# A change to a kernel

A Trainium2 kernel in Tile. Each change is traced through the code before it is run; then its result is given, and at the end why.

## The kernel

This version passes the check below.

~~~python
from contextlib import ExitStack
import concourse.bass as bass
import concourse.tile as tile
from concourse import mybir
from concourse.bass import ds
from concourse.masks import make_identity
from concourse._compat import with_exitstack
F32 = mybir.dt.float32
BF16 = mybir.dt.bfloat16
I32 = mybir.dt.int32
AF = mybir.ActivationFunctionType
ALU = mybir.AluOpType
ENG = mybir.EngineType
PSUM = bass.MemoryType.PSUM
DRAM = bass.MemoryType.DRAM
P = 128
C = 4
H = P // C
PAIR = 7
VIS = PAIR // 2 + 2
CHUNKS = 10
EPS = 1e-5
LEAD = 0x40000000
FAR = 1.0e6
def sort_plan(width):
    full = 1
    while full < width:
        full *= 2
    blocks = width // P
    def signs(a, n, s):
        if n == P:
            return {a // P: s} if a < width else {}
        h = n // 2
        if a + h >= width:
            return signs(a, h, s)
        return {**signs(a, h, -s), **signs(a + h, h, s)}
    block_sign = signs(0, full, 1)
    merges = []
    k = 8
    while (1 << (k - 7)) <= full:
        half = 1 << (k - 8)
        neg, keep = [], []
        for a in range(0, width, 2 * half):
            both = a + half < width
            (neg if both else keep).append((a, min(half, width - a)))
            if both:
                keep.append((a + half, min(half, width - a - half)))
        steps = []
        d = half
        while d >= 1:
            pairs, rest = [], []
            for a in range(0, width, 2 * d):
                n = max(0, min(d, width - a - d))
                if n:
                    pairs.append((a, a + d, n))
                if n < d and a + n < width:
                    rest.append((a + n, min(d - n, width - a - n)))
            steps.append((d, pairs, rest))
            d //= 2
        merges.append((k, half, neg, keep, steps))
        k += 1
    return blocks, block_sign, merges
def merged(ranges):
    out = []
    for a, n in ranges:
        if out:
            s, step, c, m = out[-1]
            if m == n and (c == 1 or a == s + step * c):
                out[-1] = (s, a - s if c == 1 else step, c + 1, m)
                continue
        out.append((a, 0, 1, n))
    return out
def view(t, r):
    a, step, c, n = r
    dims = [list(t.ap[0])] + ([[step, c]] if c > 1 else []) + [[1, n]]
    return bass.AP(tensor=t.tensor, offset=t.offset + a, ap=dims)
@with_exitstack
def kernel_body(
    ctx: ExitStack,
    tc: tile.TileContext,
    x: bass.AP,
    src: bass.AP,
    dst: bass.AP,
    w_l: bass.AP,
    b_l: bass.AP,
    w_r: bass.AP,
    w_self: bass.AP,
    b_self: bass.AP,
    w_neigh: bass.AP,
    b_neigh: bass.AP,
    gamma: bass.AP,
    beta: bass.AP,
    out: bass.AP,
):
    nc = tc.nc
    N, D = x.shape
    E = src.shape[0]
    NK = D // P
    NB = (N + P - 1) // P
    BITS = N.bit_length()
    NONE = (1 << BITS) - 1
    M = (E + P - 1) // P
    W = (M + P - 1) // P * P
    NW = (2 * M + PAIR - 1) // PAIR
    Q = (NW + 2 * C - 1) // (2 * C) * 2
    NP = N + P
    ctx.enter_context(tc.manual_schedule())
    const = ctx.enter_context(tc.tile_pool(name="const", bufs=1))
    dram = ctx.enter_context(tc.tile_pool(name="dram", bufs=1, space=DRAM))
    h_d = dram.tile([NP, D], F32, name="h_d")
    acc_d = dram.tile([NB * P, D + 1], F32, name="acc_d")
    iota = const.tile([P, P], F32, name="iota")
    nc.gpsimd.iota(iota, pattern=[[1, P]], base=0, channel_multiplier=0,
                   allow_small_or_imprecise_dtypes=True)
    ident = const.tile([P, P], F32, name="ident")
    make_identity(nc, ident)
    pidx = const.tile([P, 1], F32, name="pidx")
    nc.gpsimd.iota(pidx, pattern=[[0, 1]], base=0, channel_multiplier=1,
                   allow_small_or_imprecise_dtypes=True)
    slot = const.tile([P, 1], F32, name="slot")
    for c in range(C):
        nc.vector.tensor_scalar(slot[c * H:(c + 1) * H], pidx[c * H:(c + 1) * H], float(-H * c),
                                None, op0=ALU.add)
    ones = const.tile([P, P], F32, name="ones")
    nc.vector.memset(ones, 1.0)
    ones_b = const.tile([P, 1], BF16, name="ones_b")
    nc.vector.memset(ones_b, 1.0)
    eps = const.tile([P, 1], F32, name="eps")
    nc.vector.memset(eps, EPS)
    last, mid = [const.tile([P, P], F32, name=n) for n in ("last", "mid")]
    for t, row in ((last, P - 1), (mid, P // 2 - 1)):
        nc.vector.tensor_scalar(t, ones, pidx, None, op0=ALU.mult)
        nc.vector.tensor_scalar(t, t, float(row), None, op0=ALU.is_equal)
    def row_bcast(v, name):
        t = const.tile([P, D], F32, name=name)
        nc.scalar.dma_start(t, bass.AP(tensor=v.tensor, offset=v.offset, ap=[[0, P], [1, D]]))
        return t
    def load_weights(wa, wb, layer):
        pair = []
        for w, tag in ((wa, "wa"), (wb, "wb")):
            t = const.tile([P, NK, D], F32, name=f"{tag}{layer}")
            nc.scalar.dma_start(t, w.rearrange("(k p) o -> p k o", p=P))
            pair.append(t)
        return pair
    def both(o, a, b, op):
        nc.vector.scalar_tensor_tensor(o, a, 1.0, b, op0=ALU.mult, op1=op)
    blocks, block_sign, merges = sort_plan(W)
    sign0 = const.tile([P, W], F32, name="sign0")
    def make_signs(pool):
        def parity(t, n, name):
            u = pool.tile(list(t.shape), I32, name=name)
            for s in (4, 2, 1):
                nc.vector.tensor_scalar(u, t, s, None, op0=ALU.logical_shift_right)
                nc.vector.tensor_tensor(t, t, u, op=ALU.bitwise_xor)
            nc.vector.tensor_scalar(t, t, 1, None, op0=ALU.bitwise_and)
            f = u.bitcast(F32)
            nc.vector.tensor_copy(f, t)
            if n % 2:
                nc.vector.tensor_scalar(f, f, 2.0, -1.0, op0=ALU.mult, op1=ALU.add)
            else:
                nc.vector.tensor_scalar(f, f, -2.0, 1.0, op0=ALU.mult, op1=ALU.add)
            return f
        col = pool.tile([P, 1], I32, name="col")
        nc.gpsimd.iota(col, pattern=[[0, 1]], base=0, channel_multiplier=1)
        by_col = parity(col, 7, "pc")
        low = pool.tile([P, P], I32, name="low")
        nc.gpsimd.iota(low, pattern=[[1, P]], base=0, channel_multiplier=0)
        nc.vector.tensor_scalar(low, low, 1, None, op0=ALU.logical_shift_right)
        by_low = parity(low, 6, "pl")
        for b in range(blocks):
            nc.vector.tensor_scalar(sign0[:, b * P:(b + 1) * P], by_low, by_col,
                                    float(block_sign[b]), op0=ALU.mult, op1=ALU.mult)
    class Sorter:
        def __init__(self, key, val, layer, pool, ps):
            self.pool, self.ps, self.layer = pool, ps, layer
            self.key, self.val = key, val
            self.cur = None
            self.padded = const.tile([P, 1 + W], F32, name=f"node{layer}")
            self.node = self.padded[:, 1:]
            self.idx = const.tile([P, W], I32, name=f"idx{layer}")
            self.lo = const.tile([P, C * Q + 1], F32, name=f"lo{layer}")
            self.lo_i = const.tile([1, C * Q + 1], I32, name=f"lo_i{layer}")
            self.rel = const.tile([P, Q, VIS, C], F32, name=f"rel{layer}")
            self.flag = const.tile([1, 1], I32, name=f"flag{layer}")
        def fresh(self):
            return self.pool.tile([P, W], F32, name="srt", bufs=2)
        def load(self):
            a = self.pool.tile([P, W], I32, name="key_i")
            b = self.pool.tile([P, W], I32, name="val_i")
            full, rem = E // P, E % P
            for t, v, fill in ((a, self.key, NONE), (b, self.val, 0)):
                nc.vector.memset(t, fill)
                nc.sync.dma_start(t[:, :full], v[:full * P].rearrange("(p c) -> p c", p=P))
                if rem:
                    nc.sync.dma_start(t[:rem, full:full + 1],
                                      v[full * P:].rearrange("(p c) -> p c", c=1))
            nc.vector.tensor_scalar(a, a, BITS, LEAD, op0=ALU.logical_shift_left,
                                    op1=ALU.bitwise_or)
            nc.vector.tensor_tensor(a, a, b, op=ALU.bitwise_or)
            self.cur = self.fresh()
            nc.vector.tensor_tensor(self.cur, a.bitcast(F32), sign0, op=ALU.mult)
        def step(self, d, pairs, rest):
            old, new = self.cur, self.fresh()
            los = merged([(a, n) for a, b, n in pairs])
            his = merged([(b, n) for a, b, n in pairs])
            assert [r[1:] for r in los] == [r[1:] for r in his]
            for lo, hi in zip(los, his):
                A, B, X, Y = view(old, lo), view(old, hi), view(new, lo), view(new, hi)
                both(X, A, B, ALU.min)
                both(Y, A, B, ALU.max)
            for r in merged(rest):
                nc.vector.tensor_copy(view(new, r), view(old, r))
            self.cur = new
        def low_steps(self, k):
            d = 1 << (min(k, 7) - 1)
            while d >= 1:
                yield False, lambda d=d: self.step(
                    d, [(a, a + d, d) for a in range(0, W, 2 * d)], [])
                d //= 2
        def turn(self, neg, keep):
            p = self.ps.tile([P, 2 * D], F32, name="turn")
            for b in range(blocks):
                nc.tensor.transpose(p[:, b * P:(b + 1) * P], self.cur[:, b * P:(b + 1) * P], ident)
            new = self.fresh()
            if neg:
                for (eng, scale), ranges in ((("act", -1.0), neg), (("dve", 1.0), keep)):
                    for r in merged(ranges):
                        if eng == "act":
                            nc.scalar.mul(view(new, r), view(p, r), scale)
                        else:
                            nc.vector.tensor_copy(view(new, r), view(p, r))
            else:
                nc.scalar.copy(new[:, :D], p[:, :D])
                nc.vector.tensor_copy(new[:, D:W], p[:, D:W])
            self.cur = new
        def runs(self):
            yield False, self.load
            for k in range(1, 8):
                yield from self.low_steps(k)
                if k < 7:
                    yield False, lambda k=k: self.flip(k)
            for k, half, neg, keep, steps in merges:
                yield True, lambda neg=neg, keep=keep: self.turn(neg, keep)
                for st in steps:
                    yield False, lambda st=st: self.step(*st)
                yield True, lambda: self.turn(None, None)
                yield from self.low_steps(k)
            def end():
                self.turn(None, None)
                self.unpack()
            yield True, end
        def flip(self, k):
            v = self.cur.rearrange("p (c s) -> p c s", s=2 << k)[:, :, :1 << k]
            nc.vector.tensor_scalar(v, v, -1.0, None, op0=ALU.mult)
        def as_given(self):
            full = M - 1
            ints, f32 = [], []
            for i, (v, fill, skip) in enumerate(((self.key, NONE, 0), (self.val, 0, 0),
                                                 (self.key, NONE, 1))):
                t = self.pool.tile([P, blocks, P], I32, name=("key_i", "val_i", "next_i")[i])
                nc.vector.memset(t[:, full // P:, :], fill)
                eng = nc.sync
                a = full // P
                if a:
                    eng.dma_start(t[:, :a, :], v[skip:skip + a * P * P]
                                  .rearrange("(b p c) -> p b c", p=P, c=P))
                b = full % P
                if b:
                    eng.dma_start(t[:b, a, :], v[skip + a * P * P:skip + full * P]
                                  .rearrange("(p c) -> p c", c=P))
                r = E - full * P - skip
                if r:
                    eng.dma_start(t[b:b + 1, a, :r], v[skip + full * P:E].unsqueeze(0))
                ints.append(t)
                if i < 2:
                    f = self.pool.tile([P, blocks, P], F32, name="srt", bufs=2)
                    nc.vector.tensor_copy(f, t)
                    f32.append(f)
            for f, o in zip(f32, (self.node, self.idx)):
                p = self.ps.tile([P, 2 * D], F32, name="turn")
                for b in range(blocks):
                    nc.tensor.transpose(p[:, b * P:(b + 1) * P], f[:, b, :], ident)
                nc.scalar.copy(o[:, :D], p[:, :D])
                nc.vector.tensor_copy(o[:, D:W], p[:, D:W])
            nxt = ints[2]
            nc.vector.tensor_tensor(nxt, ints[0], nxt, op=ALU.is_gt)
            worst = self.pool.tile([P, 1], F32, name="worst")
            nc.vector.tensor_reduce(worst, nxt.rearrange("p b c -> p (b c)"),
                                    axis=mybir.AxisListType.X, op=ALU.max)
            p = self.ps.tile([P, 2 * D], F32, name="turn")
            nc.tensor.matmul(p[:1, :1], worst, ones[:, :1], start=True, stop=True)
            self.mixed = const.tile([1, 1], I32, name=f"mixed{self.layer}")
            nc.vector.tensor_copy(self.mixed, p[:1, :1])
        def unpack(self):
            k = self.cur.bitcast(I32)
            nc.vector.tensor_scalar(self.idx, k, NONE, None, op0=ALU.bitwise_and)
            n = self.pool.tile([P, W], I32, name="key_i")
            nc.vector.tensor_scalar(n, k, BITS, NONE, op0=ALU.logical_shift_right,
                                    op1=ALU.bitwise_and)
            nc.vector.tensor_copy(self.node, n)
        def place(self):
            lo, pad = self.lo, self.padded
            nc.vector.memset(pad[:, 0:1], float(NONE))
            ends = self.ps.tile([P, 2 * D], F32, name="turn")
            ne, no = (NW + 1) // 2, NW // 2
            half = PAIR // 2 + 1
            for a, sel, off, n in ((0, last, 0, ne), (D // 2, mid, half, no),
                                   (D, last, PAIR - 1, ne - 1), (D + D // 2, last, half - 1, no)):
                nc.tensor.matmul(ends[:, a:a + n], sel, bass.AP(
                    tensor=pad.tensor, offset=pad.offset + off,
                    ap=[list(pad.ap[0]), [PAIR, n]]), start=True, stop=True)
            nc.vector.memset(lo, float(N))
            nc.vector.tensor_copy(view(lo, (0, 2, ne, 1)), ends[:, :ne].unsqueeze(2))
            nc.vector.tensor_copy(view(lo, (1, 2, no, 1)),
                                  ends[:, D // 2:D // 2 + no].unsqueeze(2))
            nc.vector.memset(lo[:, 0:1], 0.0)
            nc.vector.tensor_copy(self.lo_i, lo[:1, :])
            bad = self.pool.tile([1, 2 * NW + C], F32, name="bad")
            nc.vector.memset(bad, 0.0)
            nc.vector.tensor_tensor(bad[:, :NW], lo[:1, 1:NW + 1], lo[:1, :NW], op=ALU.subtract)
            nc.vector.tensor_scalar(bad[:, :NW], bad[:, :NW], float(H), None, op0=ALU.is_gt)
            one = lo[:1, :]
            nc.vector.tensor_tensor(bad[:, NW:NW + ne - 1].unsqueeze(2),
                                    view(one, (2, 2, ne - 1, 1)),
                                    ends[:1, D:D + ne - 1].unsqueeze(2), op=ALU.is_equal)
            nc.vector.tensor_tensor(bad[:, NW + ne - 1:2 * NW - 1].unsqueeze(2),
                                    view(one, (1, 2, no, 1)),
                                    ends[:1, D + D // 2:D + D // 2 + no].unsqueeze(2),
                                    op=ALU.is_equal)
            for i, e in enumerate([Q * c for c in range(1, C)] + [NW]):
                t = bad[:, 2 * NW - 1 + i:2 * NW + i]
                nc.vector.tensor_tensor(t, lo[:1, e:e + 1], lo[:1, e - 2:e - 1], op=ALU.subtract)
                nc.vector.tensor_scalar(t, t, float(H), None, op0=ALU.is_lt)
            nbad = self.pool.tile([1, 1], F32, name="nbad")
            nc.vector.tensor_reduce(nbad, bad, axis=mybir.AxisListType.X, op=ALU.add)
            nc.vector.tensor_copy(self.flag, nbad)
            for c in range(C):
                for i, off in ((0, 0), (1, half)):
                    nodes = bass.AP(tensor=pad.tensor, offset=pad.offset + PAIR * Q // 2 * c + off,
                                    ap=[list(pad.ap[0]), [PAIR, Q // 2], [1, VIS]])
                    rel = self.rel.rearrange("p (q i) v c -> p q i v c", i=2)[:, :, i, :, c]
                    first = view(lo, (c * Q + i, 2, Q // 2, 1))
                    nc.vector.tensor_tensor(rel, nodes, first.to_broadcast([P, Q // 2, VIS]),
                                            op=ALU.subtract)
    def drain(runs):
        for _, trace in runs:
            trace()
    def layer_norm(y, v, nr, work):
        stats = work.tile([P, nc.vector.BN_STATS_DIM], F32, name="stats")
        nc.vector.bn_stats(stats[:nr], v)
        mv = work.tile([P, nc.vector.BN_AGGR_DIM], F32, name="mv")
        nc.vector.bn_aggr(mv[:nr], stats[:nr])
        rstd = work.tile([P, 1], F32, name="rstd")
        nc.scalar.activation(rstd[:nr], mv[:nr, 1:2], AF.Sqrt, bias=eps[:nr])
        nc.vector.reciprocal(rstd[:nr], rstd[:nr])
        nc.vector.tensor_scalar(y, v, mv[:nr, 0:1], rstd[:nr], op0=ALU.subtract, op1=ALU.mult)
    biases = {}
    def finish0(nr, po, own, some, work):
        po = po[:nr]
        nc.vector.scalar_tensor_tensor(po, biases["bl"][:nr], some[:nr], po,
                                       op0=ALU.mult, op1=ALU.add)
        v = work.tile([P, D], F32, name="v", bufs=1)
        both(v[:nr], po, own[:nr], ALU.add)
        y = work.tile([P, D], F32, name="y")
        layer_norm(y[:nr], v[:nr], nr, work)
        return y
    def finish1(nr, po, own, some, work):
        po = po[:nr]
        nc.vector.scalar_tensor_tensor(po, biases["bn"][:nr], some[:nr], po,
                                       op0=ALU.mult, op1=ALU.add)
        both(po, po, biases["bs"][:nr], ALU.add)
        nc.vector.scalar_tensor_tensor(po, po, 0.0, own[:nr], op0=ALU.max, op1=ALU.add)
        layer_norm(po, po, nr, work)
        both(po, po, biases["ga"][:nr], ALU.mult)
        both(po, po, biases["be"][:nr], ALU.add)
        y = work.tile([P, D], F32, name="y")
        both(y[:nr], po, own[:nr], ALU.add)
        layer_norm(y[:nr], y[:nr], nr, work)
        return y
    def inverse(deg, nr, work):
        inv = work.tile([P, 1], F32, name="inv")
        nc.vector.tensor_scalar(inv[:nr], deg, 1.0, None, op0=ALU.max)
        nc.vector.reciprocal(inv[:nr], inv[:nr])
        some = work.tile([P, 1], F32, name="some")
        nc.vector.tensor_scalar(some[:nr], deg, 1.0, None, op0=ALU.min)
        return inv, some
    def transposed(v, nr, name, work, ps):
        p = ps.tile([P, NK, P], F32, name="tp")
        for k in range(NK):
            nc.tensor.transpose(p[:, k, :nr], v[:nr, k * P:(k + 1) * P], ident[:nr, :nr])
        t = work.tile([P, NK, P], F32, name=name)
        nc.scalar.copy(t[:, :, :nr], p[:, :, :nr])
        return t
    def project(po, aT, w, nr, first, end):
        for k in range(NK):
            nc.tensor.matmul(po[:nr], aT[:, k, :nr], w[:, k, :],
                             start=first and k == 0, stop=end and k == NK - 1)
    def grouped(s, table, w_n, w_s, layer, finish, dest, other):
        with tc.tile_pool(name=f"g{layer}", bufs=2) as work, tc.tile_pool(
            name=f"gp{layer}", bufs=1, space=PSUM
        ) as ps:
            chunks, hots, state = {}, {}, {}
            cols = ps.tile([P, H], F32, name="cols")
            nc.vector.tensor_copy(cols, iota[:, :H])
            def windows(g):
                return [c for c in range(C) if c * Q + g < NW]
            def own_tiles(g):
                half = PAIR // 2 + 1
                return range(g // 2 * PAIR + (half if g % 2 else 0),
                             g // 2 * PAIR + (PAIR if g % 2 else half))
            def gather(t, m):
                nc.gpsimd.indirect_dma_start(
                    out=t, out_offset=None, in_=table,
                    in_offset=bass.IndirectOffsetOnAxis(ap=s.idx[:, m:m + 1], axis=0))
            def fetch(g):
                for t in ([-1] if g == 0 else []) + list(own_tiles(g)):
                    rows = work.tile([P, C, D], F32, name="rows", bufs=CHUNKS)
                    chunks[t] = {}
                    for c in windows(g):
                        m = c * (Q // 2 * PAIR) + t
                        if 0 <= m < M:
                            gather(rows[:, c, :], m)
                            chunks[t][c] = rows[:, c, :]
            def visit_tiles(g):
                t = own_tiles(g)
                return range(t.start - 1, t.stop)
            def match(g):
                hot = work.tile([P, VIS * C, H], F32, name="hot")
                n = len(visit_tiles(g)) * C
                both(hot[:, :n], s.rel[:, g].rearrange("p v c -> p (v c)")[:, :n].unsqueeze(2)
                     .to_broadcast([P, n, H]),
                     cols.unsqueeze(1).to_broadcast([P, n, H]), ALU.is_equal)
                hots[g] = hot
            def shrink(g):
                hb = work.tile([P, VIS * C, H], BF16, name="hotb", bufs=1)
                n = len(visit_tiles(g)) * C
                nc.scalar.copy(hb[:, :n], hots[g][:, :n])
                hots[g] = (hots[g], hb)
            def start(w, t):
                return nc.values_load(
                    s.lo_i[:1, w:w + 1], engines=[ENG.SP], min_val=0, max_val=t.shape[0] - H,
                    skip_runtime_bounds_check_because="the windows hold: N - H at most, or N "
                    "in a table of N + 128")
            def slots(g, beyond):
                n = H * len(windows(g))
                r = work.tile([P, 1], F32, name="r")
                for c in windows(g):
                    a, w = H * c, c * Q + g
                    nc.vector.tensor_scalar(r[a:a + H], slot[a:a + H], s.lo[a:a + H, w:w + 1],
                                            None, op0=ALU.add)
                    if beyond:
                        far = work.tile([P, 1], F32, name="far")
                        nc.vector.tensor_scalar(far[a:a + H], r[a:a + H],
                                                s.lo[a:a + H, w + 1:w + 2], FAR,
                                                op0=ALU.is_ge, op1=ALU.mult)
                        both(r[a:a + H], r[a:a + H], far[a:a + H], ALU.add)
                if not beyond:
                    nc.vector.tensor_scalar(r[:n], r[:n], float(N - 1), None, op0=ALU.min)
                i = work.tile([P, 1], I32, name="ri")
                nc.vector.tensor_copy(i[:n], r[:n])
                return i
            def begin(g):
                n = H * len(windows(g))
                own = work.tile([P, D], F32, name="own", bufs=3)
                state[g] = {"nr": n, "own": own}
                if g == (NW - 1) % Q and table.shape[0] < NP:
                    nc.gpsimd.indirect_dma_start(
                        out=own[:n], out_offset=None, in_=table,
                        in_offset=bass.IndirectOffsetOnAxis(ap=slots(g, False)[:n, :1], axis=0))
                    return
                for c in windows(g):
                    nc.sync.dma_start(own[H * c:H * (c + 1)],
                                      table[ds(start(c * Q + g, table), H), :])
            def visits(g, some):
                if "agg" not in state[g]:
                    state[g]["agg"] = ps.tile([P, D], F32, name="agg", bufs=2)
                agg, hot = state[g]["agg"], hots[g][0]
                for v, t in list(enumerate(visit_tiles(g)))[some]:
                    for c in windows(g):
                        ts = [u for u in visit_tiles(g) if c in chunks[u]]
                        if t in ts:
                            nc.tensor.matmul(agg[H * c:H * (c + 1), :], hot[:, C * v + c, :],
                                             chunks[t][c], start=t == ts[0], stop=t == ts[-1])
            def count(g):
                st, hb = state[g], hots[g][1]
                nr = st["nr"]
                deg = ps.tile([P, 1], F32, name="deg")
                n = len(visit_tiles(g))
                for v in range(n):
                    nc.tensor.matmul(deg[:nr],
                                     hb[:, C * v:C * v + nr // H, :].rearrange("p c h -> p (c h)"),
                                     ones_b, start=(v == 0), stop=(v == n - 1))
                st["inv"], st["some"] = inverse(deg[:nr], nr, work)
            def average(g):
                st = state[g]
                nr = st["nr"]
                st["mean"] = work.tile([P, D], F32, name="mean")
                nc.scalar.mul(st["mean"][:nr], st["agg"][:nr], st["inv"][:nr])
            def turn(g, v):
                st = state[g]
                st[v + "T"] = transposed(st[v], st["nr"], v + "T", work, ps)
            def dense(g, v):
                st = state[g]
                if v == "own":
                    st["po"] = ps.tile([P, D], F32, name="po", bufs=1 + layer)
                project(st["po"], st[v + "T"], w_s if v == "own" else w_n, st["nr"],
                        v == "own", v == "mean")
            def store(g):
                st = state.pop(g)
                nr = st["nr"]
                y = finish(nr, st["po"], st["own"], st["some"], work)
                if g in (Q - 1, (NW - 1) % Q):
                    nc.gpsimd.indirect_dma_start(
                        out=dest,
                        out_offset=bass.IndirectOffsetOnAxis(ap=slots(g, True)[:nr, :1], axis=0),
                        in_=y[:nr], in_offset=None, bounds_check=N - 1, oob_is_err=False)
                    return
                put = []
                for c in windows(g):
                    put.append(nc.sync.dma_start(dest[ds(start(c * Q + g, dest), H), :],
                                                 y[H * c:H * (c + 1)]))
                    for p in put[:-1]:
                        tc.declare_no_dep(put[-1].ins, p.ins, reason="the windows hold: H rows "
                                          "from a window end before the next part of the nodes")
            runs = list(other)
            def more(count, tensor):
                while runs and count and runs[0][0] == tensor:
                    runs.pop(0)[1]()
                    count -= 1
            match(0)
            shrink(0)
            fetch(0)
            begin(0)
            for g in range(Q + 1):
                if g + 1 < Q:
                    fetch(g + 1)
                    match(g + 1)
                    begin(g + 1)
                if g < Q:
                    visits(g, slice(0, 2))
                if g:
                    turn(g - 1, "mean")
                    dense(g - 1, "own")
                if g < Q:
                    visits(g, slice(2, 3))
                if g:
                    dense(g - 1, "mean")
                if g < Q:
                    turn(g, "own")
                    visits(g, slice(3, None))
                    count(g)
                    average(g)
                if g:
                    store(g - 1)
                more(1, True)
                if g + 1 < Q:
                    shrink(g + 1)
                more(5, False)
            drain(runs)
    def plain(s, table, w_n, w_s, layer, finish, dest):
        with tc.tile_pool(name=f"p{layer}", bufs=1) as work, tc.tile_pool(
            name=f"pp{layer}", bufs=1, space=PSUM
        ) as ps:
            zero = work.tile([P, D + 1], F32, name="zero")
            nc.vector.memset(zero, 0.0)
            for b in range(NB):
                nc.sync.dma_start(acc_d[b * P:(b + 1) * P, :], zero)
            tri = work.tile([P, P], F32, name="tri")
            nc.vector.tensor_scalar(tri, iota, pidx, None, op0=ALU.is_gt)
            with tc.For_i(0, M, 1) as t:
                n = work.tile([P, 1], F32, name="n")
                nc.vector.tensor_copy(n, s.node[:, ds(t, 1)])
                i = work.tile([P, 1], I32, name="i")
                nc.vector.tensor_copy(i, s.idx[:, ds(t, 1)])
                rows = work.tile([P, D], F32, name="rows1")
                nc.gpsimd.indirect_dma_start(
                    out=rows, out_offset=None, in_=table,
                    in_offset=bass.IndirectOffsetOnAxis(ap=i[:, :1], axis=0))
                nb = work.tile([P, P], F32, name="nb")
                nc.vector.tensor_scalar(nb, ones, n, None, op0=ALU.mult)
                pt = ps.tile([P, P], F32, name="pt")
                nc.tensor.transpose(pt, nb, ident)
                same = work.tile([P, P], F32, name="same")
                nc.vector.tensor_scalar(same, pt, n, None, op0=ALU.is_equal)
                before = work.tile([P, P], F32, name="before")
                nc.vector.tensor_tensor(before, same, tri, op=ALU.mult)
                sums = ps.tile([P, 3 * D], F32, name="sums")
                nc.tensor.matmul(sums[:, :D], same, rows, start=True, stop=True)
                nc.tensor.matmul(sums[:, D:D + 1], same, ones[:, :1], start=True, stop=True)
                nc.tensor.matmul(sums[:, 2 * D:2 * D + 1], before, ones[:, :1],
                                 start=True, stop=True)
                a = work.tile([P, 1], F32, name="a")
                nc.vector.tensor_scalar(a, sums[:, 2 * D:2 * D + 1], 1.0, FAR, op0=ALU.min,
                                        op1=ALU.mult)
                nc.vector.tensor_tensor(a, a, n, op=ALU.add)
                ai = work.tile([P, 1], I32, name="ai")
                nc.vector.tensor_copy(ai, a)
                got = work.tile([P, D + 1], F32, name="got")
                nc.vector.memset(got, 0.0)
                nc.gpsimd.indirect_dma_start(
                    out=got, out_offset=None, in_=acc_d,
                    in_offset=bass.IndirectOffsetOnAxis(ap=ai[:, :1], axis=0),
                    bounds_check=N - 1, oob_is_err=False)
                nc.vector.tensor_tensor(got, got, sums[:, :D + 1], op=ALU.add)
                nc.gpsimd.indirect_dma_start(
                    out=acc_d, out_offset=bass.IndirectOffsetOnAxis(ap=ai[:, :1], axis=0),
                    in_=got, in_offset=None, bounds_check=N - 1, oob_is_err=False)
        with tc.tile_pool(name=f"q{layer}", bufs=1) as work, tc.tile_pool(
            name=f"qp{layer}", bufs=1, space=PSUM
        ) as ps:
            for b in range(NB):
                nr = min(P, N - b * P)
                agg = work.tile([P, D + 1], F32, name="agg")
                nc.sync.dma_start(agg, acc_d[b * P:(b + 1) * P, :])
                own = work.tile([P, D], F32, name="own")
                nc.sync.dma_start(own[:nr], table[b * P:b * P + nr, :])
                inv, some = inverse(agg[:nr, D:D + 1], nr, work)
                mean = work.tile([P, D], F32, name="mean")
                nc.scalar.mul(mean[:nr], agg[:nr, :D], inv[:nr])
                ownT = transposed(own, nr, "ownT", work, ps)
                meanT = transposed(mean, nr, "meanT", work, ps)
                po = ps.tile([P, D], F32, name="po")
                project(po, ownT, w_s, nr, True, False)
                project(po, meanT, w_n, nr, False, True)
                y = finish(nr, po, own, some, work)
                nc.sync.dma_start(dest[b * P:b * P + nr, :], y[:nr])
    spool = ctx.enter_context(tc.tile_pool(name="sort", bufs=1))
    sort_banks = ExitStack()
    sps = sort_banks.enter_context(tc.tile_pool(name="sortp", bufs=1, space=PSUM))
    s0 = Sorter(dst, src, 0, spool, sps)
    s0.as_given()
    biases["bl"] = row_bcast(b_l, "bl_t")
    w0 = load_weights(w_l, w_r, 0)
    mixed = nc.values_load(s0.mixed[:1, :1], min_val=0, max_val=P)
    with tc.If(mixed > 0):
        make_signs(spool)
        drain(s0.runs())
    s0.place()
    tail = spool.tile([P, H], F32, name="tail")
    nc.vector.memset(tail, 0.0)
    nc.sync.dma_start(h_d[N:, :].rearrange("p (a b) -> p a b", b=H),
                      tail.unsqueeze(1).to_broadcast([P, D // H, H]))
    w1 = load_weights(w_neigh, w_self, 1)
    for v, name in ((b_self, "bs"), (b_neigh, "bn"), (gamma, "ga"), (beta, "be")):
        biases[name] = row_bcast(v, name)
    s1 = Sorter(src, dst, 1, spool, sps)
    def sort_and_place(s):
        yield False, lambda: make_signs(spool)
        yield from s.runs()
        yield True, s.place
    f0 = nc.values_load(s0.flag[:1, :1], min_val=0, max_val=2 * NW + C)
    with tc.If(f0 == 0) as cmp:
        grouped(s0, x, *w0, 0, finish0, h_d, sort_and_place(s1))
    with cmp.Else():
        drain(sort_and_place(s1))
        plain(s0, x, *w0, 0, finish0, h_d)
    sort_banks.close()
    f1 = nc.values_load(s1.flag[:1, :1], min_val=0, max_val=2 * NW + C)
    with tc.If(f1 == 0) as cmp:
        grouped(s1, h_d, *w1, 1, finish1, out, iter(()))
    with cmp.Else():
        plain(s1, h_d, *w1, 1, finish1, out)
_INS = ['x', 'src', 'dst', 'L0_gnn_W_l', 'L0_gnn_b_l', 'L0_gnn_W_r', 'L1_gnn_W_self',
        'L1_gnn_b_self', 'L1_gnn_W_neigh', 'L1_gnn_b_neigh', 'L1_gnn_ln_gamma', 'L1_gnn_ln_beta']
_TRANSPOSED = {'L0_gnn_W_l', 'L0_gnn_W_r', 'L1_gnn_W_self', 'L1_gnn_W_neigh'}
def kernel(**inputs):
    import numpy as _np
    import concourse.bacc as _bacc
    import concourse.tile as _tile
    from concourse import mybir as _mybir
    from concourse.bass_utils import run_bass_kernel_spmd as _run
    nc = _bacc.Bacc("TRN2", target_bir_lowering=False, num_devices=1)
    arrays, args = {}, []
    for name in _INS:
        a = _np.asarray(inputs[name])
        a = _np.ascontiguousarray(a.T if name in _TRANSPOSED else a)
        arrays[f"in_{name}_dram"] = a
        args.append(nc.dram_tensor(f"in_{name}_dram", a.shape, _mybir.dt.from_np(a.dtype), kind="ExternalInput").ap())
    n, d = inputs['x'].shape
    out = nc.dram_tensor("out_0_dram", (n, d), _mybir.dt.float32, kind="ExternalOutput").ap()
    with _tile.TileContext(nc) as tc:
        kernel_body(tc, *args, out)
    r = _run(nc, [arrays], core_ids=[0])
    return r.results[0]["out_0_dram"]
~~~

## The check

Each version is built for the chip and then run in the instruction-level simulator with its race detector on. The run must end, and the outputs must be finite and agree with the reference within bounds. A version can fail by a data race, a semaphore race, a deadlock, NaN or inf, wrong values, a read of memory that it has not written, or a refusal by the build. The simulator fills memory that was never written with NaN and refuses most reads of bytes that still belong to an earlier tile. Tile gives a tile its slot at its first write; tiles of one tag take their slots in the order in which the code first writes them, while other ready work may be reordered; a deadlock over slots is found when the kernel is built.

## Change 1, to the kernel above

~~~diff
--- before.py
+++ after.py
@@ -101,8 +101,7 @@
     NONE = (1 << BITS) - 1
     M = (E + P - 1) // P
     W = (M + P - 1) // P * P
-    NW = (2 * M + PAIR - 1) // PAIR
-    Q = (NW + 2 * C - 1) // (2 * C) * 2
+    LOOP = NONE + 1
     NP = N + P
     ctx.enter_context(tc.manual_schedule())
     const = ctx.enter_context(tc.tile_pool(name="const", bufs=1))
@@ -171,8 +170,12 @@
             nc.vector.tensor_scalar(sign0[:, b * P:(b + 1) * P], by_low, by_col,
                                     float(block_sign[b]), op0=ALU.mult, op1=ALU.mult)
     class Sorter:
-        def __init__(self, key, val, layer, pool, ps):
-            self.pool, self.ps, self.layer = pool, ps, layer
+        def __init__(self, key, val, layer, pool, ps, loops):
+            self.pool, self.ps, self.layer, self.loops = pool, ps, layer, loops
+            self.M = M if not loops else (E - N + P - 1) // P
+            self.NW = (2 * self.M + PAIR - 1) // PAIR
+            self.Q = (self.NW + 2 * C - 1) // (2 * C) * 2
+            Q = self.Q
             self.key, self.val = key, val
             self.cur = None
             self.padded = const.tile([P, 1 + W], F32, name=f"node{layer}")
@@ -188,12 +191,17 @@
             a = self.pool.tile([P, W], I32, name="key_i")
             b = self.pool.tile([P, W], I32, name="val_i")
             full, rem = E // P, E % P
-            for t, v, fill in ((a, self.key, NONE), (b, self.val, 0)):
+            for t, v, fill in ((a, self.key, NONE), (b, self.val, NONE if self.loops else 0)):
                 nc.vector.memset(t, fill)
                 nc.sync.dma_start(t[:, :full], v[:full * P].rearrange("(p c) -> p c", p=P))
                 if rem:
                     nc.sync.dma_start(t[:rem, full:full + 1],
                                       v[full * P:].rearrange("(p c) -> p c", c=1))
+            if self.loops:
+                same = self.pool.tile([P, W], I32, name="next_i")
+                nc.vector.tensor_tensor(same, a, b, op=ALU.is_equal)
+                nc.vector.tensor_scalar(same, same, 2 * BITS, None, op0=ALU.logical_shift_left)
+                nc.vector.tensor_tensor(b, b, same, op=ALU.bitwise_or)
             nc.vector.tensor_scalar(a, a, BITS, LEAD, op0=ALU.logical_shift_left,
                                     op1=ALU.bitwise_or)
             nc.vector.tensor_tensor(a, a, b, op=ALU.bitwise_or)
@@ -295,11 +303,29 @@
             k = self.cur.bitcast(I32)
             nc.vector.tensor_scalar(self.idx, k, NONE, None, op0=ALU.bitwise_and)
             n = self.pool.tile([P, W], I32, name="key_i")
-            nc.vector.tensor_scalar(n, k, BITS, NONE, op0=ALU.logical_shift_right,
-                                    op1=ALU.bitwise_and)
+            nc.vector.tensor_scalar(n, k, BITS, NONE | (LOOP if self.loops else 0),
+                                    op0=ALU.logical_shift_right, op1=ALU.bitwise_and)
             nc.vector.tensor_copy(self.node, n)
+            if self.loops:
+                nc.vector.tensor_scalar(self.idx, self.idx, N - 1, None, op0=ALU.min)
+        def each_has_a_loop(self, bad):
+            a, n = (E - N) // P, M - (E - N) // P
+            row = self.pool.tile([P, n], F32, name="row")
+            nc.gpsimd.iota(row, pattern=[[P, n]], base=a * P - (E - N) + LOOP,
+                           channel_multiplier=1, allow_small_or_imprecise_dtypes=True)
+            found = self.pool.tile([P, 2], F32, name="found")
+            both(row, row, self.node[:, a:M], ALU.is_equal)
+            nc.vector.tensor_reduce(found[:, 0:1], row, axis=mybir.AxisListType.X, op=ALU.add)
+            loop = self.fresh()
+            nc.vector.tensor_scalar(loop, self.node, float(LOOP), None, op0=ALU.is_ge)
+            nc.vector.tensor_reduce(found[:, 1:2], loop, axis=mybir.AxisListType.X, op=ALU.add)
+            p = self.ps.tile([P, 2 * D], F32, name="turn")
+            nc.tensor.matmul(p[:1, :2], ones[:, :1], found, start=True, stop=True)
+            nc.vector.tensor_scalar(bad, p[:1, :2], float(-N), None, op0=ALU.add)
+            nc.vector.tensor_scalar(bad[:, 1:2], bad[:, 1:2], float(E - W * P), None, op0=ALU.add)
+            nc.vector.tensor_scalar(bad, bad, 0.0, None, op0=ALU.not_equal)
         def place(self):
-            lo, pad = self.lo, self.padded
+            lo, pad, Q, NW = self.lo, self.padded, self.Q, self.NW
             nc.vector.memset(pad[:, 0:1], float(NONE))
             ends = self.ps.tile([P, 2 * D], F32, name="turn")
             ne, no = (NW + 1) // 2, NW // 2
@@ -315,8 +341,10 @@
                                   ends[:, D // 2:D // 2 + no].unsqueeze(2))
             nc.vector.memset(lo[:, 0:1], 0.0)
             nc.vector.tensor_copy(self.lo_i, lo[:1, :])
-            bad = self.pool.tile([1, 2 * NW + C], F32, name="bad")
+            bad = self.pool.tile([1, 2 * NW + C + 2], F32, name="bad")
             nc.vector.memset(bad, 0.0)
+            if self.loops:
+                self.each_has_a_loop(bad[:, 2 * NW + C:])
             nc.vector.tensor_tensor(bad[:, :NW], lo[:1, 1:NW + 1], lo[:1, :NW], op=ALU.subtract)
             nc.vector.tensor_scalar(bad[:, :NW], bad[:, :NW], float(H), None, op0=ALU.is_gt)
             one = lo[:1, :]
@@ -366,9 +394,12 @@
         return y
     def finish1(nr, po, own, some, work):
         po = po[:nr]
-        nc.vector.scalar_tensor_tensor(po, biases["bn"][:nr], some[:nr], po,
-                                       op0=ALU.mult, op1=ALU.add)
-        both(po, po, biases["bs"][:nr], ALU.add)
+        if some is None:
+            both(po, po, biases["bs + bn"][:nr], ALU.add)
+        else:
+            nc.vector.scalar_tensor_tensor(po, biases["bn"][:nr], some[:nr], po,
+                                           op0=ALU.mult, op1=ALU.add)
+            both(po, po, biases["bs"][:nr], ALU.add)
         nc.vector.scalar_tensor_tensor(po, po, 0.0, own[:nr], op0=ALU.max, op1=ALU.add)
         layer_norm(po, po, nr, work)
         both(po, po, biases["ga"][:nr], ALU.mult)
@@ -377,8 +408,12 @@
         both(y[:nr], po, own[:nr], ALU.add)
         layer_norm(y[:nr], y[:nr], nr, work)
         return y
-    def inverse(deg, nr, work):
+    def inverse(deg, nr, work, loops=False):
         inv = work.tile([P, 1], F32, name="inv")
+        if loops:
+            nc.vector.tensor_scalar(inv[:nr], deg, 1.0, None, op0=ALU.add)
+            nc.vector.reciprocal(inv[:nr], inv[:nr])
+            return inv, None
         nc.vector.tensor_scalar(inv[:nr], deg, 1.0, None, op0=ALU.max)
         nc.vector.reciprocal(inv[:nr], inv[:nr])
         some = work.tile([P, 1], F32, name="some")
@@ -399,9 +434,13 @@
         with tc.tile_pool(name=f"g{layer}", bufs=2) as work, tc.tile_pool(
             name=f"gp{layer}", bufs=1, space=PSUM
         ) as ps:
+            M, NW, Q = s.M, s.NW, s.Q
             chunks, hots, state = {}, {}, {}
             cols = ps.tile([P, H], F32, name="cols")
             nc.vector.tensor_copy(cols, iota[:, :H])
+            if s.loops:
+                biases["bs + bn"] = biases["bs"]
+                both(biases["bs"], biases["bs"], biases["bn"], ALU.add)
             def windows(g):
                 return [c for c in range(C) if c * Q + g < NW]
             def own_tiles(g):
@@ -490,10 +529,12 @@
                     nc.tensor.matmul(deg[:nr],
                                      hb[:, C * v:C * v + nr // H, :].rearrange("p c h -> p (c h)"),
                                      ones_b, start=(v == 0), stop=(v == n - 1))
-                st["inv"], st["some"] = inverse(deg[:nr], nr, work)
+                st["inv"], st["some"] = inverse(deg[:nr], nr, work, s.loops)
             def average(g):
                 st = state[g]
                 nr = st["nr"]
+                if s.loops:
+                    both(st["agg"][:nr], st["agg"][:nr], st["own"][:nr], ALU.add)
                 st["mean"] = work.tile([P, D], F32, name="mean")
                 nc.scalar.mul(st["mean"][:nr], st["agg"][:nr], st["inv"][:nr])
             def turn(g, v):
@@ -570,6 +611,11 @@
             with tc.For_i(0, M, 1) as t:
                 n = work.tile([P, 1], F32, name="n")
                 nc.vector.tensor_copy(n, s.node[:, ds(t, 1)])
+                if s.loops:
+                    loop = work.tile([P, 1], F32, name="loop")
+                    nc.vector.tensor_scalar(loop, n, float(LOOP), float(-LOOP), op0=ALU.is_ge,
+                                            op1=ALU.mult)
+                    nc.vector.tensor_tensor(n, n, loop, op=ALU.add)
                 i = work.tile([P, 1], I32, name="i")
                 nc.vector.tensor_copy(i, s.idx[:, ds(t, 1)])
                 rows = work.tile([P, D], F32, name="rows1")
@@ -627,7 +673,7 @@
     spool = ctx.enter_context(tc.tile_pool(name="sort", bufs=1))
     sort_banks = ExitStack()
     sps = sort_banks.enter_context(tc.tile_pool(name="sortp", bufs=1, space=PSUM))
-    s0 = Sorter(dst, src, 0, spool, sps)
+    s0 = Sorter(dst, src, 0, spool, sps, False)
     s0.as_given()
     biases["bl"] = row_bcast(b_l, "bl_t")
     w0 = load_weights(w_l, w_r, 0)
@@ -643,19 +689,19 @@
     w1 = load_weights(w_neigh, w_self, 1)
     for v, name in ((b_self, "bs"), (b_neigh, "bn"), (gamma, "ga"), (beta, "be")):
         biases[name] = row_bcast(v, name)
-    s1 = Sorter(src, dst, 1, spool, sps)
+    s1 = Sorter(src, dst, 1, spool, sps, True)
     def sort_and_place(s):
         yield False, lambda: make_signs(spool)
         yield from s.runs()
         yield True, s.place
-    f0 = nc.values_load(s0.flag[:1, :1], min_val=0, max_val=2 * NW + C)
+    f0 = nc.values_load(s0.flag[:1, :1], min_val=0, max_val=2 * s0.NW + C)
     with tc.If(f0 == 0) as cmp:
         grouped(s0, x, *w0, 0, finish0, h_d, sort_and_place(s1))
     with cmp.Else():
         drain(sort_and_place(s1))
         plain(s0, x, *w0, 0, finish0, h_d)
     sort_banks.close()
-    f1 = nc.values_load(s1.flag[:1, :1], min_val=0, max_val=2 * NW + C)
+    f1 = nc.values_load(s1.flag[:1, :1], min_val=0, max_val=2 * s1.NW + C + 2)
     with tc.If(f1 == 0) as cmp:
         grouped(s1, h_d, *w1, 1, finish1, out, iter(()))
     with cmp.Else():
~~~

### Trace

1. The diff, hunk by hunk.
 - Global `NW`, `Q` go; `LOOP = NONE + 1` comes.
 - `Sorter.__init__` takes `loops` and sets its own `M`, `NW`, `Q`.
 - `load` pads values with `NONE`, adds tile `same` (tag `next_i`) and sets bit `2 * BITS` where key equals value.
 - `unpack` keeps one more bit of the key and clamps `idx`.
 - New `each_has_a_loop`: SBUF tags `row`, `found`, `srt`, and a PSUM tile of tag `turn`.
 - `place` rebinds `Q`, `NW`; `bad` grows by two columns; the new method is called after the memset of `bad`.
 - `finish1` and `inverse` get a loops form; `grouped` rebinds `M`, `NW`, `Q` and rewrites `biases["bs"]` in place.
 - `count` passes `s.loops`; `average` adds `own` into `agg` (PSUM).
 - `plain` strips `LOOP` from `n`; the two `values_load` bounds change.

2. Removed names. Does any use of the global `NW` or `Q` remain? `place` has `lo, pad, Q, NW = ...`, `grouped` has `M, NW, Q = s.M, s.NW, s.Q`, `__init__` has `Q = self.Q`, and the bounds use `s0.NW`, `s1.NW`. In `__init__`, `M if not loops` reads the outer `M`, since only `self.M` is assigned. Closed by those bindings.

3. Sort key. A word holds the value in bits 0..BITS-1, the key in BITS..2·BITS-1, the loop bit at 2·BITS and `LEAD` at bit 30. With BITS = 12 as a sample, the loop bit is 24; the exponent byte reaches 0x83, so no inf or NaN arises. In `unpack`, `LEAD` lands at bit 30 - 12 = 18 and the mask `NONE | LOOP` covers bits 0..12, so it is dropped. Padding has key equal to value equal to `NONE`, is marked as a loop, and sorts behind every real loop. Its `idx` becomes `N - 1` by the `min`. The printed lines leave N out; the layout holds for BITS up to 14.

4. Tag `next_i`. `as_given` of `s0` uses it as `[P, blocks, P]` I32, the same bytes as `[P, W]`, and its last reader is the reduce into `worst`, before `s1` loads. `same` dies at the OR into `b`. Closed.

5. Counting loops. Element `m * P + p` of the sorted list is `node[p, m]`. `row` holds `P*j + a*P - (E-N) + LOOP + p`, which at position E-N+i is `LOOP + i`. A perfect set gives column 0 the sum N. Column 1 counts N real loops plus `W*P - E` paddings, and the code subtracts N and `W*P - E`. Both give 0, then `not_equal` 0. An accidental match at the ragged ends only sets the flag and sends the kernel to `plain`. The matmul has K = 128, M = 1, N = 2, written by `found[:, 0:1]` and `found[:, 1:2]` beforehand. The values are right.

6. The slot of `p` in `each_has_a_loop`. The lines are `p = self.ps.tile([P, 2 * D], F32, name="turn")` and, in `place`, `ends = self.ps.tile([P, 2 * D], F32, name="turn")`. Both draw on `tc.tile_pool(name="sortp", bufs=1, space=PSUM)`. Is `ends` finished when `p` is first written?
 - `place` order: four matmuls write `ends`; two copies read `ends[:, :ne]` and `ends[:, D // 2:...]`; `lo_i` is copied; `bad` is cleared; then the call.
 - Inside: iota, compare, two reduces, the matmul that first writes `p`, then `tensor_scalar(bad, p[:1, :2], ...)`.
 - After the call: `ends[:1, D:D + ne - 1]` and `ends[:1, D + D // 2:D + D // 2 + no]` are read by the two `is_equal` instructions.
 So `ends` has two readers left. With one slot, `p` needs its release, and the release depends on all accessors of `ends`.

7. Does that wait close into a cycle? The matmul into `p` waits for the release of `ends`. The release waits for the two `is_equal` reads on VectorE. In code order these stand behind the three `tensor_scalar` lines on `bad`, the first of which reads `p`. The Trainium skill's page on PSUM states that the VectorE queue is strict FIFO, so the reads cannot overtake once emitted in that order. Thus: matmul `p`, then read of `p`, then reads of `ends`, then release, then matmul `p`. A cycle.

8. Can a reorder break it? By data the `ends` reads do not need `p`: they write `bad[:, NW:2 * NW - 1]`, while the new method writes `bad[:, 2 * NW + C:]`. A free scheduler could pull them forward while the matmul lacks its slot. But the kernel has `ctx.enter_context(tc.manual_schedule())`, and `grouped` interleaves its work by hand, which points to the code's order being kept. The definition of `manual_schedule` is not printed. Checked against the earlier code, each `turn` tile (in `turn`, `as_given`, `place`) is fully read before the next one is written; none of it relies on a reorder. The cycle therefore stands, with a residue of doubt.

9. Does the path get built? `s1` has `loops=True`, and `sort_and_place(s1)` is traced in both the `If` and `Else` of `f0`. `s.place` is traced in each, so the tile order exists at build time whatever the data.

10. Remaining places. `loop = self.fresh()` uses `srt` with two slots; `cur` was last read in `unpack`, so it is free. `lo` for `s1`: an even window w = 2i reads node column 7i-1, and w < 2M/7 gives 7i < M, so only full non-loop columns are read. The other three selections stay inside for the same reason. Loop nodes in `rel` give at least LOOP minus lo; with lo at most N - 32 that exceeds 31, so no false match.

11. `average`: `agg` in PSUM plus `own` in SBUF, written to PSUM as fp32; one PSUM input and a 4-byte write are legal. The next `agg` matmuls go to the other of two buffers and start with `start=`. `deg + 1` agrees with one loop per node.

12. `finish1` and biases: the in-place sum in `bs` runs only in the `f1 == 0` branch; `plain` reads the untouched `bs` and `bn` at run time, and its `inverse` returns a real `some`. `plain` removes `LOOP`, and padding becomes `NONE`, which the bounds check drops. Closed.

13. Weighing. The arithmetic traces cleanly. The one fault is the second single-slot `turn` tile opened while `ends` still has two later reads. In the kept order it is a slot cycle, met at build before any simulation. The forecast is a deadlock; a pass would need the scheduler to hoist the `ends` reads past the read of `p`.

Verdict before the run: it deadlocks (chance of passing: 14 in 100).

### Result

The version deadlocked.

~~~text
DeadlockException: Deadlock detected!
Tile rows_8734 (needed by I-8737, InstDMACopy from kernel.py::451) is waiting for a slot of tag 'rows' (without tag= or offset=, a tile's tag is its name) of pool 'g0' (bufs=10); all of that tag's slots are held by rows_8231, rows_8361, rows_8374, rows_8387, rows_8555, rows_8568, rows_8581, rows_8594, rows_8708, rows_8721.
Tile turn_8525 (needed by I-8526, InstMatmult from kernel.py::323) is waiting for a slot of tag 'turn' (without tag= or offset=, a tile's tag is its name) of pool 'sortp' (bufs=1); all of that tag's slots are held by turn_8505.
If the tiles on a line above must be live at the same time, raise bufs= for their tag or give some of them another tag.
  line 727, in kernel: with _tile.TileContext(nc) as tc:
~~~

## Trying a fix

Steps 6 to 8 found this fault: `turn_8525`, needed by matmul I-8526, is `p`, and its holder `turn_8505` is `ends`. The line on `rows_8734`, at I-8737, likely follows from the stalled TensorE. The call must move behind the last read of `ends`.

~~~diff
--- before.py
+++ after.py
@@ -344,6 +344,4 @@
             bad = self.pool.tile([1, 2 * NW + C + 2], F32, name="bad")
             nc.vector.memset(bad, 0.0)
-            if self.loops:
-                self.each_has_a_loop(bad[:, 2 * NW + C:])
             nc.vector.tensor_tensor(bad[:, :NW], lo[:1, 1:NW + 1], lo[:1, :NW], op=ALU.subtract)
             nc.vector.tensor_scalar(bad[:, :NW], bad[:, :NW], float(H), None, op0=ALU.is_gt)
@@ -360,4 +358,6 @@
                 nc.vector.tensor_tensor(t, lo[:1, e:e + 1], lo[:1, e - 2:e - 1], op=ALU.subtract)
                 nc.vector.tensor_scalar(t, t, float(H), None, op0=ALU.is_lt)
+            if self.loops:
+                self.each_has_a_loop(bad[:, 2 * NW + C:])
             nbad = self.pool.tile([1, 1], F32, name="nbad")
             nc.vector.tensor_reduce(nbad, bad, axis=mybir.AxisListType.X, op=ALU.add)
~~~

Both `is_equal` reads of `ends` now precede the matmul into `p`, so the single `turn` slot is free in code order. The call still follows the memset of `bad` and precedes the reduce into `nbad`, so the flag is complete. No tile or byte is added. The remaining risk is a second fault hidden so far: the wait on `rows` having its own cause, or wrong values in the layer with loops. The count and the window arithmetic hold, so a pass is likely. Chance of passing: 88 in 100.

The patched version passed the check.

The run confirms the cause and the patch, one move of one call: the wait on `rows`, which the try called likely a consequence, went away with it. It was not run on a chip. The patch cures the fault for the check and keeps all of change 1. It gives up only the earlier place of the loop count, which now follows the window tests in `place`. The check asked for no other change. The try's "The count and the window arithmetic hold" says more than the code shows, as the hindsight tells for steps 5 and 10.

## Why change 1 failed

The rule that decides the case comes from the code and the message: a `bufs=1` tag has one slot, and a second tile gets it only after the last use of the first. Before the change `place` opened only `ends`, so no second `turn` tile arose while its later reads were outstanding.

On a chip. The build stops while the instructions are being ordered, so no program exists and nothing reaches a chip.

On a chip. The build stops while the instructions are being ordered, so no program exists and nothing reaches a chip.

The trace in hindsight. The forecast reached the real cause; steps 6, 7 and 9 decided it and hold.

Step 5 is false in "only sets the flag". If a node lacks its loop and the node before it has two, column 0 falls short by one, and one accidental match at the ragged ends can bring it back to N, so that this test does not set the flag. Whether that can happen depends on data and sizes that are not printed, and no run shows it.

Step 10 is false in "stay inside for the same reason". The `mid` selection reads node column 7i+3, and an odd window with 2i+1 < 2M/7 only gives 7i+4 ≤ M. That column can be M-1, which may be partly loops; whether it is depends on E and N, which are not printed, and no run shows it. The same step's "lo at most N - 32" is false for the last window: `lo[NW]` is N, and the `float(H)` test with `is_gt` lets the flag stay 0 only if that window starts at N - 32 or later. Where `LOOP` is at most N + 30, a loop node can then match a slot there, but the slot stands for a row of N or more, which the bounds-checked store drops.

Step 8 rested on the unprinted `manual_schedule`; the deadlock settles that the `ends` reads were not hoisted past the read of `p`, and the patched version passed once the code itself put them first.

To carry over. When a change makes a helper take a tile, check at the call whether all slots of its tag are held by tiles that still have uses after the call. It deadlocks where those uses, by data or by a kept order, come behind the new tile's own.
